# A change to a kernel

A Trainium2 kernel in raw Bass. Each change is traced through the code before it is run; then its result is given, and at the end why.

## The inputs

From the reference program:

~~~python
kernel_name = 'mk_conv_seq_d2_conv_nchw128_r2_a7c1d2'
~~~

The reference program's inputs, by name, type and shape:

~~~text
x: float32 [4, 64, 32, 32]
L0_conv_norm_w: float32 [64]
L0_conv_norm_b: float32 [64]
L0_conv_Wq: float32 [64, 64]
L0_conv_bq: float32 [64]
L0_conv_Wk: float32 [64, 64]
L0_conv_bk: float32 [64]
L0_conv_Wv: float32 [64, 64]
L0_conv_bv: float32 [64]
L0_conv_Wo: float32 [64, 64]
L0_conv_bo: float32 [64]
L1_conv_gamma: float32 [64]
L1_conv_beta: float32 [64]
L1_conv_wq: float32 [64, 64]
L1_conv_bq: float32 [64]
L1_conv_wk: float32 [64, 64]
L1_conv_bk: float32 [64]
L1_conv_wv: float32 [64, 64]
L1_conv_bv: float32 [64]
L1_conv_wo: float32 [64, 64]
L1_conv_bo: float32 [64]
~~~

## The kernel

This version passes the check below.

~~~python
from contextlib import ExitStack
import concourse.bass as bass
from concourse import mybir
ALU = mybir.AluOpType
ACT = mybir.ActivationFunctionType
AX = mybir.AxisListType
F32 = mybir.dt.float32
F32R = mybir.dt.float32r
P = 128
C = P // 2
WA = WB = 0
WQ, WK = WA, WA + C
NORM_W, NORM_B, BIAS_QK = P, P + 1, P + 2
VAL_T = P + 3
OUT_W = VAL_T + P
BIAS_O, BIAS_V = OUT_W + P, OUT_W + P + 1
LAYER_COLS = OUT_W + P + 2
EPS = (1e-5, 1e-6)
LAYERS = 2
RING = 3
LEAD = 2
EARLY = 3
CHUNKS = 4
def attention_pair(nc, x, layer_params, consts, out):
    B, _, HALF = x.shape
    N = 2 * HALF
    TILES = N // P
    UNITS = LAYERS * B
    ADDS = TILES - 1
    SCALE = float(C) ** -0.5
    JS = HALF // P
    GN = 7
    STATS = 6
    IN_PLACE = list(range(32))
    PAIRED = [lane ^ 1 for lane in IN_PLACE]
    with ExitStack() as ctx:
        def sb(name, shape, dt=F32):
            return ctx.enter_context(nc.sbuf_tensor(name, shape, dt))
        def psum(name, shape):
            return ctx.enter_context(nc.psum_tensor(name, shape, F32))
        def sem(name):
            return ctx.enter_context(nc.semaphore(name))
        xs = sb("xs", [P, (LAYERS + 1) * B * HALF])
        layer = [sb(f"layer{n}", [P, LAYER_COLS]) for n in range(LAYERS)]
        wvo = [sb(f"wvo{n}", [P, P]) for n in range(LAYERS)]
        out_const = [sb(f"out_const{n}", [P, 1]) for n in range(LAYERS)]
        bias_q = [sb(f"bias_q{n}", [P, 1]) for n in range(LAYERS)]
        bias_k = [sb(f"bias_k{n}", [P, 1]) for n in range(LAYERS)]
        ident = sb("ident", [P, P])
        ones = sb("ones", [P, C])
        ones_r = sb("ones_r", [P, P], F32R)
        minus_half = sb("minus_half", [P, 1])
        stats = sb("stats", [P, 4 * STATS])
        group = sb("group", [P, 2])
        neg_mean = sb("neg_mean", [P, 1])
        var_eps = sb("var_eps", [P, 1])
        rstd = sb("rstd", [P, 1])
        gain = sb("gain", [P, 1])
        shift = sb("shift", [P, 1])
        h = sb("h", [P, HALF])
        q_hi = [sb(f"q_hi{b}", [P, HALF], F32R) for b in range(RING)]
        q_lo = [sb(f"q_lo{b}", [P, HALF], F32R) for b in range(RING)]
        keys = [sb(f"keys{b}", [P, 2 * N], F32R) for b in range(RING)]
        q_row = [sb(f"q_row{b}", [P, HALF], F32R) for b in range(2)]
        vals = [sb(f"vals{b}", [P, HALF]) for b in range(RING)]
        neg_part = [sb(f"neg_part{b}", [P, 2 * TILES]) for b in range(2)]
        neg_max = [sb(f"neg_max{b}", [P, TILES]) for b in range(2)]
        max_rows = sb("max_rows", [TILES, P], F32R)
        probs = [sb(f"probs{t}", [P, N]) for t in range(TILES)]
        prob_sum = [sb(f"prob_sum{b}", [P, N]) for b in range(2)]
        attn = [sb(f"attn{b}", [P, HALF]) for b in range(2)]
        den = sb("den", [P, HALF])
        rden = sb("rden", [P, HALF])
        ps_scores = [psum(f"ps_scores{b}", [P, N]) for b in range(2)]
        ps_max = psum("ps_max", [P, N])
        ps_attn = psum("ps_attn", [P, HALF])
        ps_misc = psum("ps_misc", [P, HALF])
        x_in = [sem(f"x_in{b}") for b in range(B)]
        params_in = [sem(f"params_in{n}") for n in range(LAYERS)]
        consts_in = sem("consts_in")
        ones_set = sem("ones_set")
        half_set = sem("half_set")
        ones_r_set = sem("ones_r_set")
        wvo_zero = sem("wvo_zero")
        rows_zero = sem("rows_zero")
        biases_set = sem("biases_set")
        setup_mm = sem("setup_mm")
        setup_done = sem("setup_done")
        gn_step = sem("gn_step")
        var_ready = sem("var_ready")
        rstd_ready = sem("rstd_ready")
        h_ready = sem("h_ready")
        proj_mm = sem("proj_mm")
        q_hi_done = sem("q_hi_done")
        k_hi_done = sem("k_hi_done")
        q_lo_done = sem("q_lo_done")
        k_lo_done = sem("k_lo_done")
        v_mm = sem("v_mm")
        v_copied = sem("v_copied")
        x_biased = sem("x_biased")
        full_done = sem("full_done")
        k_hi_swapped = [sem(f"k_hi_swapped{b}") for b in range(RING)]
        k_lo_swapped = [sem(f"k_lo_swapped{b}") for b in range(RING)]
        max_mm = sem("max_mm")
        max_done = sem("max_done")
        max_ready = sem("max_ready")
        max_turned = sem("max_turned")
        max_staged = sem("max_staged")
        row_in = [sem(f"row_in{b}") for b in range(2)]
        scores_mm = sem("scores_mm")
        exp_done = sem("exp_done")
        pv_mm = sem("pv_mm")
        added = sem("added")
        late_added = sem("late_added")
        den_mm = sem("den_mm")
        den_copied = sem("den_copied")
        attn_copied = sem("attn_copied")
        rden_done = sem("rden_done")
        normed = sem("normed")
        final_done = sem("final_done")
        last_normed = sem("last_normed")
        last_final = sem("last_final")
        stored = sem("stored")
        full_q, full_k = attn
        LAST = UNITS - 1
        LATE = prob_sum[(LAST + 1) % 2]
        def slot(unit):
            return slice(unit * HALF, (unit + 1) * HALF)
        def chunk(c):
            return slice(c * HALF // CHUNKS, (c + 1) * HALF // CHUNKS)
        def last_half(part):
            at = (LAST + B) * HALF + part * HALF // 2
            return slice(at, at + HALF // 2)
        def halves():
            return (slice(0, HALF), slice(HALF, N))
        def last_swap(unit):
            return 32 * (unit // RING + 1)
        def last_row(unit):
            return 16 * (unit // 2 + 1)
        block = ctx.enter_context(nc.Block())
        @block.sync
        def _(sp):
            for b in range(B):
                sp.dma_start(xs[:, slot(b)], x[b]).then_inc(x_in[b], 16)
            def swap_k_hi(u):
                t = keys[u % RING]
                sp.wait_ge(k_hi_done, u + 1)
                sp.dma_start(t[0:C, N:N + HALF].bitcast(F32), t[C:P, 0:HALF].bitcast(F32)).then_inc(k_hi_swapped[u % RING], 16)
                sp.dma_start(t[C:P, N:N + HALF].bitcast(F32), t[0:C, 0:HALF].bitcast(F32)).then_inc(k_hi_swapped[u % RING], 16)
            def swap_k_lo(u):
                t = keys[u % RING]
                sp.wait_ge(k_lo_done, u + 1)
                sp.dma_start(t[0:C, N + HALF:2 * N].bitcast(F32), t[C:P, HALF:N].bitcast(F32)).then_inc(k_lo_swapped[u % RING], 16)
                sp.dma_start(t[C:P, N + HALF:2 * N].bitcast(F32), t[0:C, HALF:N].bitcast(F32)).then_inc(k_lo_swapped[u % RING], 16)
            def place_rows(u):
                sp.wait_ge(max_staged, u + 1)
                if u < 2:
                    sp.wait_ge(rows_zero, u + 1)
                rows = q_row[u % 2][0:P:C, :].bitcast(F32).rearrange("p (t n) -> p t n", t=JS)
                sp.dma_start(rows, max_rows[:, :].bitcast(F32)).then_inc(row_in[u % 2], 16)
            def store(image):
                unit = UNITS - B + image
                sp.wait_ge(final_done, unit + 1)
                sp.dma_start(out[image], xs[:, slot(unit + B)]).then_inc(stored, 16)
            swap_k_hi(0)
            swap_k_lo(0)
            swap_k_hi(1)
            place_rows(0)
            swap_k_lo(1)
            for w in range(UNITS):
                if w + 2 < UNITS:
                    swap_k_hi(w + 2)
                    swap_k_lo(w + 2)
                if w + 1 < UNITS:
                    place_rows(w + 1)
                if w > B:
                    store(w - 1 - B)
            sp.wait_ge(last_final, 1)
            sp.dma_start(out[B - 1, :, 0:HALF // 2], xs[:, last_half(0)]).then_inc(stored, 16)
            sp.wait_ge(stored, 16 * (B + 1))
        @block.gpsimd
        def _(pool):
            pool.memset(ones[:, :], 1.0).then_inc(ones_set, 1)
            pool.memset(minus_half[:, :], -0.5).then_inc(half_set, 1)
            for n in range(LAYERS):
                pool.memset(wvo[n][:, :], 0.0).then_inc(wvo_zero, 1)
            pool.memset(ones_r[:, :].bitcast(F32), 1.0).then_inc(ones_r_set, 1)
            def root(u):
                pool.wait_ge(var_ready, u + 1)
                pool.tensor_tensor(rstd[:, :], var_eps[:, :], minus_half[:, :], ALU.pow).then_inc(rstd_ready, 1)
            def add(u, t):
                pool.wait_ge(exp_done, TILES * u + t + 1)
                if t == 1:
                    if u >= 2:
                        pool.wait_ge(den_mm, u - 1)
                    first = probs[0]
                else:
                    pool.wait_ge(added, ADDS * u + t - 1)
                    first = prob_sum[u % 2]
                pool.tensor_tensor(prob_sum[u % 2][:, :], first[:, :], probs[t][:, :], ALU.add).then_inc(added, 1)
            def finish(u):
                pool.wait_ge(rden_done, CHUNKS * (u + 1))
                pool.wait_ge(attn_copied, u + 1)
                a = attn[u % 2]
                pool.tensor_tensor(a[:, :], a[:, :], rden[:, :], ALU.mult).then_inc(normed, 1)
                pool.wait_ge(normed, u + 1)
                pool.wait_ge(x_biased, u + 1)
                pool.tensor_tensor(xs[:, slot(u + B)], a[:, :], xs[:, slot(u)], ALU.add).then_inc(final_done, 1)
            def lows(u):
                pool.wait_ge(q_hi_done, u + 1)
                pool.wait_ge(full_done, 2 * u + 1)
                pool.tensor_tensor(q_lo[u][:, :], full_q[:, :], q_hi[u][:, :].bitcast(F32),
                                   ALU.subtract).then_inc(q_lo_done, 1)
                pool.wait_ge(k_hi_done, u + 1)
                pool.wait_ge(full_done, 2 * u + 2)
                pool.tensor_tensor(keys[u][:, HALF:N], full_k[:, :], keys[u][:, 0:HALF].bitcast(F32),
                                   ALU.subtract).then_inc(k_lo_done, 1)
            pool.wait_ge(half_set, 1)
            root(0)
            for b in range(2):
                pool.memset(q_row[b][:, :].bitcast(F32), 0.0).then_inc(rows_zero, 1)
            root(1)
            lows(0)
            lows(1)
            root(2)
            for w in range(UNITS):
                for t in range(1, TILES if w < LAST else EARLY):
                    if t == 4 and 0 < w < LAST - 1:
                        finish(w - 1)
                    if t == TILES - 1 and w + 3 < UNITS:
                        root(w + 3)
                    add(w, t)
        @block.scalar
        def _(act):
            for n in range(LAYERS):
                act.dma_start(layer[n][:, :], layer_params[n]).then_inc(params_in[n], 16)
            act.dma_start(ident[:, :], consts[:, 0:P]).then_inc(consts_in, 16)
            def spread_biases(n):
                act.wait_ge(params_in[n], 16)
                for rows in (slice(0, C), slice(C, P)):
                    act.activation(bias_q[n][rows, :], layer[n][0:C, BIAS_QK:BIAS_QK + 1], ACT.Copy)
                    mm = act.activation(bias_k[n][rows, :], layer[n][C:P, BIAS_QK:BIAS_QK + 1], ACT.Copy)
                mm.then_inc(biases_set, 1)
            def apply_norm(u):
                act.wait_ge(gn_step, GN * u + 7)
                if u:
                    act.wait_ge(v_mm, u)
                act.activation(h[:, :], xs[:, slot(u)], ACT.Identity, bias=shift[:, :],
                               scale=gain[:, :]).then_inc(h_ready, 1)
            def high_q(u):
                act.wait_ge(biases_set, u // B + 1)
                act.wait_ge(proj_mm, u + 1)
                act.activation(q_hi[u % RING][:, 0:HALF], ps_scores[0][:, 0:HALF], ACT.Identity,
                               bias=bias_q[u // B][:, :]).then_inc(q_hi_done, 1)
            def high_k(u):
                act.activation(keys[u % RING][:, 0:HALF], ps_scores[0][:, HALF:N], ACT.Identity,
                               bias=bias_k[u // B][:, :]).then_inc(k_hi_done, 1)
            def copy_v(u):
                act.wait_ge(v_mm, u + 1)
                act.activation(vals[u % RING][:, :], ps_misc[:, :], ACT.Copy).then_inc(v_copied, 1)
            def bias_x(u):
                act.wait_ge(setup_done, u // B + 1)
                act.wait_ge(h_ready, u + 1)
                act.activation(xs[:, slot(u)], xs[:, slot(u)], ACT.Identity,
                               bias=out_const[u // B][:, :]).then_inc(x_biased, 1)
            def stage_max(u):
                if u:
                    act.wait_ge(row_in[(u - 1) % 2], last_row(u - 1))
                act.wait_ge(max_turned, u + 1)
                act.activation(max_rows[:, :], ps_misc[0:TILES, 0:P], ACT.Copy).then_inc(max_staged, 1)
            def exp(u, t):
                act.wait_ge(scores_mm, TILES * u + t + 1)
                if u:
                    act.wait_ge(pv_mm, TILES * (u - 1) + t + 1)
                    act.wait_ge(added, ADDS * (u - 1) + max(t, 1))
                act.activation(probs[t][:, :], ps_scores[t % 2][:, :], ACT.Exp, scale=SCALE).then_inc(exp_done, 1)
            def copy_den(u):
                act.wait_ge(den_mm, u + 1)
                if u:
                    act.wait_ge(rden_done, CHUNKS * u)
                act.activation(den[:, :], ps_misc[:, :], ACT.Copy).then_inc(den_copied, 1)
            def copy_attn(u):
                act.wait_ge(pv_mm, TILES * (u + 1))
                if u >= 2:
                    act.wait_ge(normed, u - 1)
                else:
                    act.wait_ge(k_lo_done, 2)
                act.activation(attn[u % 2][:, :], ps_attn[:, :], ACT.Copy).then_inc(attn_copied, 1)
            def full(u):
                act.wait_ge(q_hi_done, u + 1)
                if u:
                    act.wait_ge(q_lo_done, u)
                act.activation(full_q[:, :], ps_scores[0][:, 0:HALF], ACT.Identity,
                               bias=bias_q[u // B][:, :]).then_inc(full_done, 1)
                if u:
                    act.wait_ge(k_lo_done, u)
                act.activation(full_k[:, :], ps_scores[0][:, HALF:N], ACT.Identity,
                               bias=bias_k[u // B][:, :]).then_inc(full_done, 1)
            def setup(n):
                act.wait_ge(setup_mm, n + 1)
                act.wait_ge(wvo_zero, n + 1)
                for half in range(2):
                    rows = slice(half * C, half * C + C)
                    act.activation(wvo[n][rows, half * C:half * C + C], ps_attn[rows, 0:C], ACT.Copy)
                act.activation(out_const[n][:, :], ps_attn[:, C:C + 1], ACT.Identity,
                               bias=layer[n][:, BIAS_O:BIAS_O + 1]).then_inc(setup_done, 1)
            def affine(u):
                p = layer[u // B]
                act.wait_ge(rstd_ready, u + 1)
                act.activation(gain[:, :], rstd[:, :], ACT.Copy,
                               scale=p[:, NORM_W:NORM_W + 1]).then_inc(gn_step, 1)
                act.wait_ge(gn_step, GN * u + 6)
                act.activation(shift[:, :], neg_mean[:, :], ACT.Identity, scale=gain[:, :],
                               bias=p[:, NORM_B:NORM_B + 1]).then_inc(gn_step, 1)
            spread_biases(0)
            setup(0)
            apply_norm(0)
            act.wait_ge(proj_mm, 1)
            high_k(0)
            full(0)
            affine(1)
            apply_norm(1)
            copy_v(0)
            high_q(1)
            high_k(1)
            full(1)
            copy_v(1)
            bias_x(0)
            bias_x(1)
            spread_biases(1)
            stage_max(0)
            setup(1)
            for w in range(UNITS):
                prep = w + 2 < UNITS
                exp(w, 0)
                exp(w, 1)
                if w:
                    copy_attn(w - 1)
                    copy_den(w - 1)
                if prep:
                    apply_norm(w + 2)
                exp(w, 2)
                exp(w, 3)
                if prep:
                    high_q(w + 2)
                    high_k(w + 2)
                    copy_v(w + 2)
                exp(w, 4)
                exp(w, 5)
                if prep:
                    bias_x(w + 2)
                if w + 1 < UNITS:
                    stage_max(w + 1)
                exp(w, 6)
                exp(w, 7)
            copy_attn(LAST)
            act.wait_ge(last_final, 2)
            act.dma_start(out[B - 1, :, HALF // 2:HALF], xs[:, last_half(1)]).then_inc(stored, 16)
        @block.vector
        def _(dve):
            def gn_group(u):
                base = GN * u
                if u:
                    dve.wait_ge(gn_step, base)
                    dve.wait_ge(rstd_ready, u)
                dve.bn_stats(stats[:, 0:STATS], xs[:, slot(u)]).then_inc(gn_step, 1)
                dve.wait_ge(gn_step, base + 1)
                dve.stream_shuffle(stats[:, STATS:2 * STATS], stats[:, 0:STATS], PAIRED).then_inc(gn_step, 1)
                dve.wait_ge(gn_step, base + 2)
                dve.stream_shuffle(stats[0:C, 2 * STATS:4 * STATS], stats[C:P, 0:2 * STATS], IN_PLACE)
                dve.stream_shuffle(stats[C:P, 2 * STATS:4 * STATS], stats[0:C, 0:2 * STATS], IN_PLACE).then_inc(gn_step, 1)
                dve.wait_ge(gn_step, base + 3)
                dve.bn_aggr(group[:, :], stats[:, :]).then_inc(gn_step, 1)
                dve.wait_ge(gn_step, base + 4)
                dve.tensor_scalar(var_eps[:, :], group[:, 1:2], EPS[u // B], None, ALU.add).then_inc(var_ready, 1)
                dve.tensor_scalar(neg_mean[:, :], group[:, 0:1], -1.0, None, ALU.mult).then_inc(gn_step, 1)
            def gn_affine(u):
                base = GN * u
                p = layer[u // B]
                dve.wait_ge(rstd_ready, u + 1)
                if u:
                    dve.wait_ge(h_ready, u)
                dve.tensor_scalar(gain[:, :], rstd[:, :], p[:, NORM_W:NORM_W + 1], None, ALU.mult).then_inc(gn_step, 1)
                dve.wait_ge(gn_step, base + 6)
                dve.tensor_scalar(shift[:, :], neg_mean[:, :], gain[:, :], p[:, NORM_B:NORM_B + 1],
                                  ALU.mult, ALU.add).then_inc(gn_step, 1)
            def low_q(u):
                dve.wait_ge(q_hi_done, u + 1)
                dve.scalar_tensor_tensor(out=q_lo[u % RING][:, :], in0=ps_scores[0][:, 0:HALF],
                                         scalar=bias_q[u // B][:, :],
                                         in1=q_hi[u % RING][:, 0:HALF].bitcast(F32),
                                         op0=ALU.add, op1=ALU.subtract).then_inc(q_lo_done, 1)
            def low_k(u):
                dve.wait_ge(k_hi_done, u + 1)
                dve.scalar_tensor_tensor(out=keys[u % RING][:, HALF:N], in0=ps_scores[0][:, HALF:N],
                                         scalar=bias_k[u // B][:, :],
                                         in1=keys[u % RING][:, 0:HALF].bitcast(F32),
                                         op0=ALU.add, op1=ALU.subtract).then_inc(k_lo_done, 1)
            def row_max(u, t, ps=ps_max):
                block_, j = divmod(t, JS)
                at = block_ * TILES + j
                dve.wait_ge(max_mm, TILES * u + t + 1)
                dve.tensor_reduce(neg_part[u % 2][:, at:at + JS + 1:JS],
                                  ps[:, :].rearrange("p (h n) -> p h n", h=2), AX.X, ALU.max,
                                  negate=True).then_inc(max_done, 1)
                if t == TILES - 1:
                    dve.wait_ge(max_done, TILES * (u + 1))
                    if u >= 2:
                        dve.wait_ge(max_turned, u - 1)
                    dve.tensor_reduce(neg_max[u % 2][:, :],
                                      neg_part[u % 2][:, :].rearrange("p (b t) -> p t b", b=2), AX.X,
                                      ALU.min).then_inc(max_ready, 1)
            def reciprocal(u, c):
                if c == 0:
                    dve.wait_ge(den_copied, u + 1)
                    if u:
                        dve.wait_ge(normed, u)
                dve.reciprocal(rden[:, chunk(c)], den[:, chunk(c)]).then_inc(rden_done, 1)
            def finish(u):
                a = attn[u % 2]
                dve.wait_ge(attn_copied, u + 1)
                dve.wait_ge(rden_done, CHUNKS * (u + 1))
                dve.tensor_tensor(a[:, :], a[:, :], rden[:, :], ALU.mult).then_inc(normed, 1)
                dve.wait_ge(normed, u + 1)
                dve.wait_ge(x_biased, u + 1)
                dve.tensor_tensor(xs[:, slot(u + B)], a[:, :], xs[:, slot(u)], ALU.add).then_inc(final_done, 1)
            def add_late(t):
                dve.wait_ge(exp_done, TILES * LAST + t + 1)
                if t == EARLY + 1:
                    dve.wait_ge(den_mm, LAST)
                    first = probs[EARLY]
                else:
                    dve.wait_ge(late_added, t - EARLY - 1)
                    first = LATE
                dve.tensor_tensor(LATE[:, :], first[:, :], probs[t][:, :], ALU.add).then_inc(late_added, 1)
            dve.wait_ge(x_in[0], 16)
            gn_group(0)
            dve.wait_ge(params_in[0], 16)
            gn_affine(0)
            dve.wait_ge(x_in[1], 16)
            gn_group(1)
            dve.wait_ge(biases_set, 1)
            dve.wait_ge(proj_mm, 1)
            dve.tensor_scalar(q_hi[0][:, :], ps_scores[0][:, 0:HALF], bias_q[0][:, :], None,
                              ALU.add).then_inc(q_hi_done, 1)
            for t in range(TILES):
                row_max(0, t, (ps_max, ps_scores[1])[t % 2])
            row_max(1, 0, ps_max)
            row_max(1, 1, ps_scores[1])
            dve.wait_ge(x_in[2], 16)
            gn_group(2)
            for b in range(3, B):
                dve.wait_ge(x_in[b], 16)
            for w in range(UNITS):
                prep = w + 2 < UNITS
                nxt = w + 1 < UNITS
                if nxt:
                    row_max(w + 1, 2)
                if prep and not w:
                    gn_affine(w + 2)
                if nxt:
                    row_max(w + 1, 3)
                if prep and w:
                    gn_affine(w + 2)
                if nxt:
                    row_max(w + 1, 4)
                if w and prep:
                    reciprocal(w - 1, 0)
                if nxt:
                    row_max(w + 1, 5)
                if w and not prep:
                    reciprocal(w - 1, 0)
                if w:
                    reciprocal(w - 1, 1)
                if prep:
                    low_q(w + 2)
                    low_k(w + 2)
                elif nxt:
                    row_max(w + 1, 6)
                if w:
                    reciprocal(w - 1, 2)
                    reciprocal(w - 1, 3)
                if prep:
                    row_max(w + 1, 6)
                if nxt:
                    row_max(w + 1, 7)
                if w >= LAST - 1:
                    finish(w - 1)
                if prep:
                    row_max(w + 2, 0)
                    row_max(w + 2, 1)
                if w + 3 < UNITS:
                    if w + 3 >= B:
                        dve.wait_ge(final_done, w + 3 - B + 1)
                    gn_group(w + 3)
                if w == LAST:
                    for t in range(EARLY + 1, TILES - 1):
                        add_late(t)
            a = attn[LAST % 2]
            dve.wait_ge(normed, LAST)
            dve.wait_ge(den_mm, UNITS)
            for c in range(CHUNKS):
                dve.reciprocal(rden[:, chunk(c)], ps_misc[:, chunk(c)]).then_inc(rden_done, 1)
            dve.wait_ge(attn_copied, UNITS)
            dve.wait_ge(x_biased, UNITS)
            dve.wait_ge(rden_done, CHUNKS * UNITS)
            for part in range(2):
                cols = slice(part * HALF // 2, (part + 1) * HALF // 2)
                dve.tensor_tensor(a[:, cols], a[:, cols], rden[:, cols], ALU.mult).then_inc(last_normed, 1)
                dve.wait_ge(last_normed, part + 1)
                dve.tensor_tensor(xs[:, last_half(part)], a[:, cols],
                                  xs[:, LAST * HALF + cols.start:LAST * HALF + cols.stop],
                                  ALU.add).then_inc(last_final, 1)
        @block.tensor
        def _(pe):
            def keep_warm(times, ps=ps_scores[1]):
                for _ in range(times):
                    pe.matmul(ps[0:C, 0:C], ones[:, :], ones[:, :], start=True, stop=True)
            def project(u):
                p = layer[u // B]
                pe.wait_ge(h_ready, u + 1)
                first, second = slice(0, C), slice(C, P)
                q, k = ps_scores[0][:, 0:HALF], ps_scores[0][:, HALF:N]
                pe.matmul(q[first, :], p[first, WQ:WQ + C], h[first, :], start=True, stop=True)
                pe.matmul(q[second, :], p[second, WQ:WQ + C], h[second, :], start=True, stop=True)
                pe.matmul(k[second, :], p[first, WK:WK + C], h[first, :], start=True, stop=True)
                pe.matmul(k[first, :], p[second, WK:WK + C], h[second, :], start=True, stop=True).then_inc(proj_mm, 1)
            def project_v(u):
                for j in range(JS):
                    cols = slice(j * P, (j + 1) * P)
                    mm = pe.matmul(ps_misc[:, cols], h[:, cols], wvo[u // B][:, :], start=True, stop=True)
                mm.then_inc(v_mm, 1)
            def max_scores(u, t, ps=ps_max):
                block_, j = divmod(t, JS)
                q, k = q_hi[u % RING], keys[u % RING]
                if t == 0:
                    pe.wait_ge(q_hi_done, u + 1)
                    pe.wait_ge(k_hi_done, u + 1)
                elif t == JS:
                    pe.wait_ge(k_hi_swapped[u % RING], last_swap(u))
                mine, cols = slice(j * P, (j + 1) * P), slice(block_ * N, block_ * N + HALF)
                pe.matmul(ps[:, 0:HALF], q[0:C, mine], k[0:C, cols], start=True, stop=True)
                pe.matmul(ps[:, HALF:N], q[C:P, mine], k[C:P, cols], start=True, stop=True).then_inc(max_mm, 1)
            def turn_max(u):
                pe.wait_ge(max_ready, u + 1)
                pe.transpose(ps_misc[0:TILES, 0:P], neg_max[u % 2][:, :], ident[:, :]).then_inc(max_turned, 1)
            def scores(u, t):
                q, ql, k, row = q_hi[u % RING], q_lo[u % RING], keys[u % RING], q_row[u % 2]
                if t == 0:
                    pe.wait_ge(k_lo_swapped[u % RING], last_swap(u))
                    pe.wait_ge(q_lo_done, u + 1)
                g = TILES * u + t
                if g >= 2:
                    pe.wait_ge(exp_done, g - 1)
                ps = ps_scores[t % 2]
                n, j = divmod(t, JS)
                a, b = (1 - n) * N + j * P, n * N + j * P
                top, low = slice(0, C), slice(C, P)
                left, right = ps[:, 0:HALF], ps[:, HALF:N]
                pe.matmul(left, k[top, a:a + P], q[top, 0:HALF], start=True, stop=False)
                pe.matmul(right, k[low, b:b + P], q[low, 0:HALF], start=True, stop=False)
                pe.matmul(left, k[top, a:a + P], ql[top, :], start=False, stop=False)
                pe.matmul(right, k[low, b:b + P], ql[low, :], start=False, stop=False)
                pe.matmul(left, k[top, a + HALF:a + HALF + P], q[top, 0:HALF], start=False, stop=False)
                pe.matmul(right, k[low, b + HALF:b + HALF + P], q[low, 0:HALF], start=False, stop=False)
                if t == 0:
                    pe.wait_ge(row_in[u % 2], last_row(u))
                pe.matmul(left, ones_r[top, :], row[top, :], start=False, stop=True)
                pe.matmul(right, ones_r[low, :], row[low, :], start=False, stop=True).then_inc(scores_mm, 1)
            def values(u, t):
                if t == 0:
                    pe.wait_ge(v_copied, u + 1)
                    if u:
                        pe.wait_ge(attn_copied, u)
                pe.wait_ge(exp_done, TILES * u + t + 1)
                n, j = divmod(t, JS)
                v = vals[u % RING][:, j * P + n * C:j * P + n * C + C]
                for half, cols in enumerate(halves()):
                    mm = pe.matmul(ps_attn[half * C:(half + 1) * C, :], v, probs[t][:, cols],
                                   start=(t == 0), stop=(t == TILES - 1))
                mm.then_inc(pv_mm, 1)
            def denominators(u):
                pe.wait_ge(added, ADDS * (u + 1))
                for half, cols in enumerate(halves()):
                    mm = pe.matmul(ps_misc[half * C:(half + 1) * C, :], ones[:, :], prob_sum[u % 2][:, cols],
                                   start=True, stop=True)
                mm.then_inc(den_mm, 1)
            def denominators_last(part):
                if part == 0:
                    pe.wait_ge(den_copied, LAST)
                    pe.wait_ge(added, ADDS * LAST + EARLY - 1)
                elif part == 1:
                    pe.wait_ge(exp_done, TILES * UNITS)
                else:
                    pe.wait_ge(late_added, TILES - EARLY - 2)
                summed = (prob_sum[LAST % 2], probs[TILES - 1], LATE)[part]
                for half, cols in enumerate(halves()):
                    mm = pe.matmul(ps_misc[half * C:(half + 1) * C, :], ones[:, :], summed[:, cols],
                                   start=(part == 0), stop=(part == 2))
                if part == 2:
                    mm.then_inc(den_mm, 1)
            def setup(n):
                p = layer[n]
                pe.wait_ge(params_in[n], 16)
                if n:
                    pe.wait_ge(setup_done, n)
                pe.matmul(ps_attn[:, 0:C], p[0:C, VAL_T:VAL_T + P], p[0:C, OUT_W:OUT_W + C], start=True, stop=True)
                pe.matmul(ps_attn[:, C:C + 1], p[0:C, OUT_W:OUT_W + P], p[0:C, BIAS_V:BIAS_V + 1],
                          start=True, stop=True).then_inc(setup_mm, 1)
            pe.wait_ge(ones_set, 1)
            keep_warm(20)
            setup(0)
            keep_warm(12)
            project(0)
            keep_warm(5)
            max_scores(0, 0, ps_max)
            max_scores(0, 1, ps_scores[1])
            pe.wait_ge(setup_done, 1)
            project_v(0)
            pe.wait_ge(max_done, 1)
            max_scores(0, 2, ps_max)
            keep_warm(4, ps_attn)
            pe.wait_ge(full_done, 2)
            project(1)
            pe.wait_ge(max_done, 2)
            max_scores(0, 3, ps_scores[1])
            pe.wait_ge(max_done, 3)
            max_scores(0, 4, ps_max)
            pe.wait_ge(v_copied, 1)
            project_v(1)
            for t in range(5, TILES):
                pe.wait_ge(max_done, t - 1)
                max_scores(0, t, (ps_max, ps_scores[1])[t % 2])
                keep_warm(6, ps_attn)
            pe.wait_ge(max_done, TILES - 1)
            max_scores(1, 0, ps_max)
            setup(1)
            pe.wait_ge(consts_in, 16)
            pe.wait_ge(v_copied, 2)
            turn_max(0)
            pe.wait_ge(max_done, TILES)
            max_scores(1, 1, ps_scores[1])
            pe.wait_ge(setup_done, 2)
            keep_warm(12, ps_attn)
            pe.wait_ge(ones_r_set, 1)
            pe.wait_ge(full_done, 4)
            for w in range(UNITS):
                prep = w + 2 < UNITS
                nxt = w + 1 < UNITS
                def next_max(m):
                    if m < TILES and nxt:
                        pe.wait_ge(max_done, TILES * (w + 1) + m)
                        max_scores(w + 1, m)
                    elif m >= TILES and prep:
                        pe.wait_ge(max_done, TILES * (w + 2) + m - TILES)
                        max_scores(w + 2, m - TILES)
                if w:
                    next_max(2)
                scores(w, 0)
                if w == 0:
                    next_max(2)
                scores(w, 1)
                next_max(3)
                if w:
                    values(w - 1, 6)
                    values(w - 1, 7)
                    if prep:
                        pe.wait_ge(max_staged, w + 1)
                        denominators(w - 1)
                next_max(4)
                scores(w, 2)
                scores(w, 3)
                if w and not prep:
                    pe.wait_ge(max_staged, min(w + 1, UNITS))
                    denominators(w - 1)
                next_max(5)
                if prep:
                    pe.wait_ge(exp_done, TILES * w + 3)
                    project(w + 2)
                    if w:
                        pe.wait_ge(den_copied, w)
                    else:
                        pe.wait_ge(max_staged, 1)
                    project_v(w + 2)
                values(w, 0)
                values(w, 1)
                next_max(6)
                if prep:
                    pe.wait_ge(q_lo_done, w + 3)
                    pe.wait_ge(k_lo_done, w + 3)
                scores(w, 4)
                scores(w, 5)
                next_max(7)
                values(w, 2)
                values(w, 3)
                if nxt:
                    if prep:
                        pe.wait_ge(v_copied, w + 3)
                    elif w:
                        pe.wait_ge(den_copied, w)
                    turn_max(w + 1)
                next_max(8)
                scores(w, 6)
                scores(w, 7)
                next_max(9)
                if w < LAST:
                    values(w, 4)
                    values(w, 5)
            denominators_last(0)
            values(LAST, 4)
            denominators_last(1)
            denominators_last(2)
            values(LAST, 5)
            values(LAST, 6)
            values(LAST, 7)
def pack_layer(np, wq, wk, bq, bk, v_rows, o_cols, bv, bo, norm_w, norm_b):
    C = wq.shape[0]
    p = np.zeros((P, LAYER_COLS), wq.dtype)
    for half, at in enumerate((WA, WB)):
        rows = slice(half * C, half * C + C)
        p[rows, at:at + C] = wq
        p[rows, at + C:at + P] = wk
        p[rows, NORM_W] = norm_w
        p[rows, NORM_B] = norm_b
        p[rows, BIAS_QK] = (bq, bk)[half]
        p[rows, BIAS_O] = bo
        p[0:C, VAL_T + half * C:VAL_T + half * C + C] = v_rows
        p[0:C, OUT_W + half * C:OUT_W + half * C + C] = o_cols
    p[0:C, BIAS_V] = bv
    return p
def kernel(**inputs):
    import numpy as np
    import concourse.bacc as bacc
    from concourse.bass_utils import run_bass_kernel_spmd
    a = {k: np.asarray(v) for k, v in inputs.items()}
    x = a["x"]
    B, C, H, W = x.shape
    half = H * W // 2
    xh = np.ascontiguousarray(x.reshape(B, C, 2, half).transpose(0, 2, 1, 3).reshape(B, 2 * C, half))
    g0 = lambda n: a["L0_conv_" + n]
    g1 = lambda n: a["L1_conv_" + n]
    layers = np.stack([
        pack_layer(np, g0("Wq"), g0("Wk"), g0("bq"), g0("bk"), g0("Wv").T, g0("Wo"), g0("bv"), g0("bo"),
                   g0("norm_w"), g0("norm_b")),
        pack_layer(np, g1("wq").T, g1("wk").T, g1("bq"), g1("bk"), g1("wv"), g1("wo").T, g1("bv"), g1("bo"),
                   g1("gamma"), g1("beta")),
    ])
    per_group = C // 32
    group = np.arange(P) % C // per_group
    consts = np.concatenate([np.eye(P), (group[:, None] == group[None, :]) / (4 * per_group)], 1).astype(np.float32)
    nc = bacc.Bacc("TRN2", target_bir_lowering=False, num_devices=1)
    arrays = {"x_dram": xh, "layers_dram": layers, "consts_dram": consts}
    aps = [nc.dram_tensor(k, v.shape, F32, kind="ExternalInput").ap() for k, v in arrays.items()]
    out = nc.dram_tensor("out_dram", xh.shape, F32, kind="ExternalOutput").ap()
    attention_pair(nc, *aps, out)
    r = run_bass_kernel_spmd(nc, [arrays], core_ids=[0])
    got = r.results[0]["out_dram"]
    return got.reshape(B, 2, C, half).transpose(0, 2, 1, 3).reshape(B, C, H, W)
~~~

## The check

Each version is built for the chip and then run in the instruction-level simulator with its race detector on. The run must end, and the outputs must be finite and agree with the reference within bounds. A version can fail by a data race, a semaphore race, a deadlock, NaN or inf, wrong values, a read of memory that it has not written, or a refusal by the build. The simulator fills memory that was never written with NaN and refuses most reads of bytes that still belong to an earlier tile.

## Change 1, to the kernel above

~~~diff
--- before.py
+++ after.py
@@ -73,8 +73,8 @@
         rden = sb("rden", [P, HALF])
         ps_scores = [psum(f"ps_scores{b}", [P, N]) for b in range(2)]
         ps_max = psum("ps_max", [P, N])
-        ps_attn = psum("ps_attn", [P, HALF])
-        ps_misc = psum("ps_misc", [P, HALF])
+        ps_pair = psum("ps_pair", [P, N])
+        ps_attn, ps_misc = ps_pair[:, 0:HALF], ps_pair[:, HALF:N]
         x_in = [sem(f"x_in{b}") for b in range(B)]
         params_in = [sem(f"params_in{n}") for n in range(LAYERS)]
         consts_in = sem("consts_in")
@@ -257,7 +257,9 @@
                                bias=bias_k[u // B][:, :]).then_inc(k_hi_done, 1)
             def copy_v(u):
                 act.wait_ge(v_mm, u + 1)
-                act.activation(vals[u % RING][:, :], ps_misc[:, :], ACT.Copy).then_inc(v_copied, 1)
+                ps = (ps_scores[1] if u >= 2 else ps_pair)[:, :].rearrange("p (h n) -> p h n", h=2)
+                act.activation(vals[u % RING][:, :].rearrange("p (h n) -> p h n", h=2), ps[:, :, 0:JS * C],
+                               ACT.Copy).then_inc(v_copied, 1)
             def bias_x(u):
                 act.wait_ge(setup_done, u // B + 1)
                 act.wait_ge(h_ready, u + 1)
@@ -526,9 +528,11 @@
                 pe.matmul(k[second, :], p[first, WK:WK + C], h[first, :], start=True, stop=True)
                 pe.matmul(k[first, :], p[second, WK:WK + C], h[second, :], start=True, stop=True).then_inc(proj_mm, 1)
             def project_v(u):
+                ps, v = ps_scores[1] if u >= 2 else ps_pair, wvo[u // B]
                 for j in range(JS):
-                    cols = slice(j * P, (j + 1) * P)
-                    mm = pe.matmul(ps_misc[:, cols], h[:, cols], wvo[u // B][:, :], start=True, stop=True)
+                    cols, at = slice(j * P, (j + 1) * P), j * C
+                    pe.matmul(ps[:, at:at + C], h[0:C, cols], v[0:C, 0:C], start=True, stop=True)
+                    mm = pe.matmul(ps[:, HALF + at:HALF + at + C], h[C:P, cols], v[C:P, C:P], start=True, stop=True)
                 mm.then_inc(v_mm, 1)
             def max_scores(u, t, ps=ps_max):
                 block_, j = divmod(t, JS)
@@ -574,7 +578,7 @@
                         pe.wait_ge(attn_copied, u)
                 pe.wait_ge(exp_done, TILES * u + t + 1)
                 n, j = divmod(t, JS)
-                v = vals[u % RING][:, j * P + n * C:j * P + n * C + C]
+                v = vals[u % RING][:, n * JS * C + j * C:n * JS * C + (j + 1) * C]
                 for half, cols in enumerate(halves()):
                     mm = pe.matmul(ps_attn[half * C:(half + 1) * C, :], v, probs[t][:, cols],
                                    start=(t == 0), stop=(t == TILES - 1))
@@ -619,7 +623,7 @@
             project_v(0)
             pe.wait_ge(max_done, 1)
             max_scores(0, 2, ps_max)
-            keep_warm(4, ps_attn)
+            keep_warm(4, ps_attn[:, HALF - C:HALF])
             pe.wait_ge(full_done, 2)
             project(1)
             pe.wait_ge(max_done, 2)
@@ -631,12 +635,12 @@
             for t in range(5, TILES):
                 pe.wait_ge(max_done, t - 1)
                 max_scores(0, t, (ps_max, ps_scores[1])[t % 2])
-                keep_warm(6, ps_attn)
+                keep_warm(6, ps_attn[:, HALF - C:HALF])
             pe.wait_ge(max_done, TILES - 1)
             max_scores(1, 0, ps_max)
+            pe.wait_ge(v_copied, 2)
             setup(1)
             pe.wait_ge(consts_in, 16)
-            pe.wait_ge(v_copied, 2)
             turn_max(0)
             pe.wait_ge(max_done, TILES)
             max_scores(1, 1, ps_scores[1])
@@ -677,10 +681,7 @@
                 if prep:
                     pe.wait_ge(exp_done, TILES * w + 3)
                     project(w + 2)
-                    if w:
-                        pe.wait_ge(den_copied, w)
-                    else:
-                        pe.wait_ge(max_staged, 1)
+                    pe.wait_ge(exp_done, TILES * w + 4)
                     project_v(w + 2)
                 values(w, 0)
                 values(w, 1)
@@ -689,15 +690,17 @@
                     pe.wait_ge(q_lo_done, w + 3)
                     pe.wait_ge(k_lo_done, w + 3)
                 scores(w, 4)
+                if prep:
+                    pe.wait_ge(v_copied, w + 3)
                 scores(w, 5)
                 next_max(7)
                 values(w, 2)
                 values(w, 3)
                 if nxt:
-                    if prep:
-                        pe.wait_ge(v_copied, w + 3)
-                    elif w:
+                    if w:
                         pe.wait_ge(den_copied, w)
+                    else:
+                        pe.wait_ge(max_staged, 1)
                     turn_max(w + 1)
                 next_max(8)
                 scores(w, 6)
~~~

### Trace

1. Hunks in order.
 - PSUM: `ps_attn` and `ps_misc` become halves of `ps_pair` [P, N].
 - `copy_v`: reads two column runs of `ps_pair` (u < 2) or `ps_scores[1]` (u >= 2) into `vals`.
 - `project_v`: two K=64 matmuls per j, at columns `at` and `HALF + at`.
 - `values`: new column index in `vals`.
 - `keep_warm(4, ...)` and `keep_warm(6, ...)`: target moves to `ps_attn[:, HALF - C:HALF]`.
 - Prologue: `v_copied` >= 2 moves ahead of `setup(1)`.
 - Loop: `project_v(w + 2)` waits on `exp_done` 8w+4 instead of `den_copied` or `max_staged`.
 - `v_copied` moves ahead of `scores(w, 5)`; `turn_max` waits on `den_copied` w, or on `max_staged` 1 at w=0.

2. Sizes. The loop calls `exp(w, 7)` last and indexes `TILES * w`, so TILES = 8, N = 1024, HALF = 512, JS = 4, C = 64. `ps_scores` takes 4 banks, `ps_max` 2 and `ps_pair` 2: eight in all, as before. `ps_attn` is the first 2 KiB bank of the pair and `ps_misc` the second. Both are now access patterns; slicing one again, as in `ps_attn[rows, 0:C]`, is what `q[first, :]` in `project` already does with a slice. Closed.

3. Values and layout. `wvo` is written only in its diagonal blocks over a zero fill. So `h[:, cols]` against the whole matrix equals `h[0:C, cols]` with `v[0:C, 0:C]` plus `h[C:P, cols]` with `v[C:P, C:P]`, each giving its own 64 columns. For j=3 the outputs are columns 192:256 and 704:768. `copy_v` takes `0:JS * C` = 0:256 of each half, so `vals` holds n*256 + j*64. `values` reads `n * JS * C + j * C`; at t=5 (n=1, j=1) that is 320:384. This agrees with the writer.

4. Are the new matmuls legal? Both operands of the second start at partition 64, and the output covers 128 partitions. Row tiles 0 and 64 may run concurrently, and the Trainium skill's PSUM page says different row tiles must not be in one bank together. Here they go to columns below 256 and to 512 and above, which are different banks. Every matmul is its own start/stop group, so clearing the bits costs nothing. The 3-D read over two banks is one start plus steps on ScalarE. Closed.

5. Steady loop, w=1 (u=3). `exp(1, 2)` and `exp(1, 3)` free `ps_scores[0]` and `ps_scores[1]`: `exp_done` 11 precedes `project(3)`, and 12 precedes `project_v(3)`. ACT issues `exp(1, 3)` before `high_q(3)`, so PE's wait needs nothing later. `copy_v(3)` then waits `v_mm` 4 and gives `v_copied` 4; PE waits `v_copied` w+3 = 4 before `scores(1, 5)` rewrites `ps_scores[1]`. `scores(1, 4)` touches only `ps_scores[0]`, guarded by `q_lo_done` and `k_lo_done` 4. No cycle: ACT reaches `copy_v(3)` before `exp(1, 4)`.

6. `ps_misc` in the loop. At w=1, `denominators(0)` follows `max_staged` 2, and `turn_max(2)` waits `den_copied` 1. At w=0, `turn_max(1)` waits `max_staged` 1. At w=LAST-1, `denominators` comes after `scores(w, 3)` and `copy_den` before `exp(w, 2)` on ACT, but `scores(w, 3)` needs only exp t=1, so PE gets through. At w=LAST there is no `turn_max`. Dropping `den_copied` from before `project_v` exposes nothing, since `project_v` no longer writes `ps_misc` there.

7. `setup` and `ps_pair` in the prologue. PE waits `setup_done` 1 before `project_v(0)`, so ACT has read `ps_attn` columns 0:65. `project_v(1)` waits `v_copied` 1. `setup(1)` rewrites columns 0:65 after `v_copied` 2. ACT reaches `copy_v(1)` before `stage_max(0)` and `setup(1)`, so that moved wait cannot hang. `turn_max(0)` also stays behind `v_copied` 2.

8. `keep_warm` against `copy_v(0)`. After `project_v(0)` raises `v_mm` to 1, PE runs `pe.wait_ge(max_done, 1)`, `max_scores(0, 2, ps_max)`, `keep_warm(4, ps_attn[:, HALF - C:HALF])`. These write partitions 0-63, columns 448:512, of the first bank of `ps_pair`. ACT's `copy_v(0)` waits only `v_mm` 1 and reads columns 0:256 of that same bank on partitions 0-127. Do the bytes overlap? No: 448 is above 256. Is the bank shared? Yes, in quadrants 0 and 1.

9. Does some wait order that pair? Between `project_v(0)` and `keep_warm(4)` PE waits only on `max_done` 1, raised by DVE's first `row_max`; that says nothing about `copy_v(0)`. On ACT, `copy_v(0)` follows `full(0)`, `affine(1)` and `apply_norm(1)`; none of them waits on anything PE does after `v_mm` 1. `pe.wait_ge(v_copied, 1)` comes only later, before `project_v(1)`. The pair is unordered both ways.

10. The second place is tighter. `project_v(1)` raises `v_mm` to 2. PE goes on to t=5: `max_done` 4, `max_scores(0, 5)`, then `keep_warm(6, ps_attn[:, HALF - C:HALF])`, and repeats at t=6 and t=7. ACT's `copy_v(1)`, after `full(1)`, reads columns 0:256 of that bank after `v_mm` 2. `v_copied` 2 is awaited only after `max_scores(1, 0)`, past all 18 matmuls. Again unordered.

11. Was this safe before? `copy_v` then read only `ps_misc`, a bank of its own, while `keep_warm` wrote `ps_attn`. The change puts `copy_v(0)` and `copy_v(1)` in both banks. The Trainium skill's PSUM page says a TensorE write and a ScalarE access to one bank × quadrant collide even at disjoint columns, and that PSUM must be guarded by bank rather than address. Choosing the tail columns avoids byte overlap but not the bank.

12. Weighing. Arithmetic, layout, loop waits and slots close. What remains is the unordered use of the first `ps_pair` bank by `keep_warm` on PE and `copy_v(0)`, `copy_v(1)` on ACT. The absence of order holds on every schedule; overlap in time is likely, but whether it is reported depends on the detector working by bank. If it compares bytes only, the version would pass. The forecast is a race reported as a PSUM bank conflict in the prologue.

Verdict before the run: it fails with a data race (chance of passing: 33 in 100).

### Result

The version failed with a data race.

~~~text
PsumBankConflict: PSUM bank conflict (core 0): Activation READ(ps_pair) and the earlier PE WRITE(ps_pair) both use PSUM bank 6, partitions 0-31, and nothing orders them: the earlier instruction is PE instruction #61 and engine Activation is only synchronized with PE instructions through #55.
Prior Instruction I-1259 :  PE Matmult out=[dt.float32@ps_pair_set+448:[[1024, 64], [1, 64]]] in=[dt.float32@ones_set:[[64, 128], [1, 64]], dt.float32@ones_set:[[64, 128], [1, 64]]] start_tensor_calc=True stop_tensor_calc=True tile_size=(128, 64) tile_position=(0, 0) 
Current Instruction I-380 : ACT Activation wait:S[v_mm]>=1 out=[dt.float32@vals0_set:[[512, 128], [1, 512]]] in=[dt.float32@ps_pair_set:[[1024, 128], [512, 2], [1, 256]], 0, 1, 0] func=ActivationFunctionType.Copy  update:S[v_copied]++1
~~~

## Trying a fix

Steps 8 and 9 found it: I-1259 at `ps_pair_set+448` is in `keep_warm(4, ...)`, and I-380, waiting `v_mm` 1, is `copy_v(0)` in bank 6. Step 10 names the same slip at `keep_warm(6, ...)`. Each needs its `v_copied` wait first.

~~~diff
--- before.py
+++ after.py
@@ -624,4 +624,5 @@
             pe.wait_ge(max_done, 1)
             max_scores(0, 2, ps_max)
+            pe.wait_ge(v_copied, 1)
             keep_warm(4, ps_attn[:, HALF - C:HALF])
             pe.wait_ge(full_done, 2)
@@ -636,4 +637,5 @@
                 pe.wait_ge(max_done, t - 1)
                 max_scores(0, t, (ps_max, ps_scores[1])[t % 2])
+                pe.wait_ge(v_copied, 2)
                 keep_warm(6, ps_attn[:, HALF - C:HALF])
             pe.wait_ge(max_done, TILES - 1)
~~~

Both copies of `ps_pair` now finish before PE warms that bank. The risk is a deadlock, but ACT reaches `copy_v(0)` and `copy_v(1)` needing nothing from PE beyond `project_v(0)` and `project_v(1)`; `full(1)` needs only GPSIMD's `lows(0)`. Later increments of `v_copied` need later `v_mm`, so no semaphore race appears. In the loop, `exp_done` and `v_copied` guard `ps_scores[1]`. A second hidden fault is the remaining doubt. Chance of passing: 90 in 100.

The patched version passed the check.

The run confirms both `v_copied` waits together; neither was tested alone, and a chip did not run them. The patch cures the fault and keeps the change, giving up the overlap of warming with the copies. "Both copies" is wrong for `keep_warm(4, ...)`: it precedes `copy_v(1)`, ordered by `v_mm` 2. "needs only GPSIMD's `lows(0)`" is wrong: `full(1)` also waits `q_hi_done` 2.

## Why change 1 failed

Two engines' PSUM accesses have to be ordered by bank and partitions, as the check tests them; the Trainium skill's PSUM page asks for the same guard, by bank and quadrant, on the chip. Before the change, `copy_v` read only the bank of `ps_misc`, and these `keep_warm` calls wrote the bank of `ps_attn`. The two are still separate banks, but `copy_v(0)` and `copy_v(1)` now read both.

A chip would be harmed where the two overlap in time: that page reports `PSUM_COLLISION`, status 1004, and wrong data for the reader even at disjoint columns.

The trace in hindsight. The forecast was right. Steps 8 and 9 decided it: shared bank, no ordering wait. The result settles the doubt in step 12 whether the detector works by bank or by byte: by bank. The second place, step 10, recounts correctly: 18 matmuls in three trips, with `v_copied` 2 awaited only afterwards. The failing run did not report it. The patched version waits for `v_copied` 2 before each of those trips' warming matmuls.

To carry over. When a change moves an engine's PSUM access into a bank that another engine also accesses, filler matmuls included, check that waits order every two of their accesses that share a bank and a quadrant: choosing disjoint columns does not separate them.
